# A change to a kernel

A Trainium2 kernel in raw Bass. Each change is traced through the code before it is run; then its result is given, and at the end why.

## The inputs

From the reference program:

~~~python
kernel_name = 'mk_gnn_preln_d1_gnn_r8_46fd88'
~~~

The reference program's inputs, by name, type and shape:

~~~text
x: float32 [12500, 160]
src: int32 [412500]
dst: int32 [412500]
edge_attr_10: float32 [412500, 10]
edge_attr_4: float32 [412500, 4]
node_vec1: float32 [12500, 1]
L0_gnn_W_si0: float32 [64, 64]
L0_gnn_W_si1: float32 [32, 32]
L0_gnn_W_l1_0: float32 [64, 64]
L0_gnn_W_l1_1: float32 [32, 32]
L0_gnn_W_l2_00: float32 [64, 64]
L0_gnn_W_l2_10: float32 [32, 64]
L0_gnn_W_l2_01: float32 [64, 32]
L0_gnn_W_l2_11: float32 [32, 32]
L0_gnn_W_fc1: float32 [10, 100]
L0_gnn_W_fc2: float32 [100, 192]
~~~

## The kernel

This version passes the check below. Parts that the changes do not touch are left out, as marked.

~~~python
import numpy as np
import concourse.bass as bass
from concourse import mybir
from contextlib import ExitStack
NODES, EDGES = 12500, 412500
C = 160
G = 4
WIN = 8
GE = G * 128
SPAN = 64
NRAW = 21
def plan(n_nodes, n_edges):
    nt = -(-n_nodes // 128)
    nt = -(-nt // 14) * 14
    ng = -(-n_edges // GE)
    return nt, ng
def reach(n_nodes, n_edges):
    nt, ng = plan(n_nodes, n_edges)
    out = []
    for j in range(nt):
        p = min(128 * (j + 1) / n_nodes, 1.0)
        end = int(np.ceil(p * n_edges / 128 + 5.5 * np.sqrt(n_edges * p * (1 - p)) / 128)) + 2
        out.append(max(min(end, G * ng), min(SPAN, G * ng)))
    return out
def due(n_nodes, n_edges):
    ready = []
    for e in reach(n_nodes, n_edges):
        ready.append(max(-(-e // G), ready[-1] + 5 if ready else 0))
    return ready
def raws(n_nodes, n_edges):
    nt, ng = plan(n_nodes, n_edges)
    ready = due(n_nodes, n_edges)
    free = [ready[j] + 6 for j in range(nt - 1) if ready[j + 1] - ready[j] >= 8 and ready[j] + 13 < ng]
    n = min(NRAW, len(free) // 3)
    return [(free[i * len(free) // n], free[i * len(free) // n] + 6) for i in range(n)]
def build(nc, a, n_nodes, n_edges):
    f32, i32, f32r = mybir.dt.float32, mybir.dt.int32, mybir.dt.float32r
    ALU = mybir.AluOpType
    ACT = mybir.ActivationFunctionType
    AX = mybir.AxisListType
    NT, NG = plan(n_nodes, n_edges)
    NP = NT * 128
    NB = 6
    LC = 7
    NCUT = min(4, NG)
    BC = 14
    EC = 12
    NEC = -(-NG // EC)
    REL = float(np.sqrt(2.0) / np.sqrt(10.0) / 10.0)
    C32 = float(1.0 / np.sqrt(32.0))
    EPS = 1e-5
    ZW = 608
    LAST = -(-n_edges // 128) - (NG - 1) * G
    ends = reach(n_nodes, n_edges)
    ready = due(n_nodes, n_edges)
    RAW = raws(n_nodes, n_edges)
    NR = len(RAW)
    NRB = 7
    CR = C + 1
    raw_of = {g: r for r, (k, g) in enumerate(RAW)}
    NCH = SPAN // 16
    ROWS = max(NG * G, SPAN) * WIN
    KB = -(-NG * G // 128)
    T = nc.dram_tensor("l_table", [NP, C], f32).ap()
    A = nc.dram_tensor("s_sums", [NP, 4, C], f32).ap()
    W = nc.dram_tensor("raw_rows", [max(NR, 1), 128, G * CR], f32).ap()
    B = nc.dram_tensor("s_tiles", [(ROWS + 1) * 8 * C], f32).ap()
    ctx = ExitStack()
    with ctx:
        def sb(name, shape, dt=f32):
            return ctx.enter_context(nc.sbuf_tensor(name, shape, dt))
        def pb(name):
            return ctx.enter_context(nc.psum_tensor(name, [128, 512], f32))
        def sem(name):
            return ctx.enter_context(nc.semaphore(name))
# ... lines 76 to 82 left out
        ident = sb("ident", [128, 128])
        iota = sb("iota", [128, 128])
        step8 = sb("step8", [128, 1])
        bl = sb("bl", [128, 704])
# ... lines 87 to 97 left out
        H = sb("H", [128, 2, 4 * C])
        hta = sb("hta", [128, 2, 512])
# ... lines 100 to 107 left out
        NY, NQ, NS = NB * G * C, 2 * G * 2 * C, 2 * G * 4 * WIN
        R = sb("R", [128, max(NY + NQ + NS, 2 * NG * G)])
        Y = R[:, 0:NY].rearrange("p (b t c) -> p b t c", b=NB, t=G)
        P = R[:, NY:NY + NQ].rearrange("p (b t c) -> p b t c", b=2, t=G)
        S = R[:, NY + NQ:NY + NQ + NS].rearrange("p (b t c) -> p b t c", b=2, t=G)
# ... lines 113 to 117 left out
        E = sb("E", [128, 3, 2 * C])
        NZ = 2 * NCH * 448
        ZD = sb("ZD", [128, NZ + 2 * NCH * 128])
        Z = ZD[:, 0:NZ].rearrange("p (b k c) -> p b k c", b=2, k=NCH)
        D = ZD[:, NZ:NZ + 2 * NCH * 128].rearrange("p (b k c) -> p b k c", b=2, k=NCH)
# ... lines 123 to 130 left out
        zz = sb("zz", [128, 2, ZW])
        zt = sb("zt", [128, 5, 128])
        os = sb("os", [128, 2, C])
        bank = [pb(f"bank{i}") for i in range(8)]
# ... lines 135 to 137 left out
        V, PE, AC, SP, PL = nc.vector, nc.tensor, nc.scalar, nc.sync, nc.gpsimd
        NLC = NT // LC
        NQ = -(-NT // 4)
        NBC = NT // BC
# ... lines 142 to 172 left out
        def link(ins):
            chain[0] += 1
            ins.then_inc(s_dv, 1)
            V.wait_ge(s_dv, chain[0])
        SP.dma_start(src_raw[:, :], a["src_raw"]).then_inc(s_sr, 16)
        xv = a["xp"].rearrange("(j p) c -> p j c", p=128)
        def load_x(c):
            SP.dma_start(x[:, c * LC:(c + 1) * LC, :], xv[:, c * LC:(c + 1) * LC, :]).then_inc(s_x[c], 16)
        XC = min(NLC, 8)
# ... lines 182 to 184 left out
        NPAD = 0
# ... lines 186 to 191 left out
        NW = 0
# ... lines 193 to 212 left out
        def map_weights():
            V.wait_ge(s_w, NW)
            three = bl[:, 0:3 * C].rearrange("p (b c) -> p b c", c=C)
            V.tensor_scalar(three[:, :, 0:64], three[:, :, 0:64], 0.125, None, ALU.mult)
            V.tensor_scalar(three[:, :, 64:C], three[:, :, 64:C], C32, None, ALU.mult)
            V.tensor_scalar(bl[:, 480:608], bl[:, 480:608], 0.125, None, ALU.mult)
            V.tensor_scalar(bl[:, 608:704], bl[:, 608:704], C32, None, ALU.mult).then_inc(s_pw, 1)
# ... lines 220 to 232 left out
        def deviations(c):
            k = slice(c * BC, (c + 1) * BC)
            V.wait_ge(s_sq, c + 1)
            link(V.reciprocal(tq[:, 2, k], tq[:, 1, k]))
            link(V.tensor_tensor(tq[:, 2, k], tq[:, 2, k], tq[:, 0, k], ALU.mult))
            link(V.tensor_tensor(tq[:, 2, k], tq[:, 2, k], tq[:, 1, k], ALU.add))
            link(V.tensor_scalar(tq[:, 2, k], tq[:, 2, k], 0.5, None, ALU.mult))
            link(V.reciprocal(rs[:, k], tq[:, 2, k]))
            V.tensor_tensor(nb[:, k], nm[:, k], rs[:, k], ALU.mult)
            V.tensor_tensor(ar[:, k], av[:, k], rs[:, k], ALU.mult).then_inc(s_ar, 1)
        def root(c):
            k = slice(c * BC, (c + 1) * BC)
            AC.wait_ge(s_var, c + 1)
            AC.activation(tq[:, 1, k], tq[:, 0, k], ACT.Sqrt).then_inc(s_sq, 1)
        def blocks(q):
            return range(4 * q, min(4 * q + 4, NT))
        fourth = [j for j in range(NT) if j % 4 == 3]
        others = [j for j in range(NT) if j % 4 != 3]
        def centre(j):
            q, b = divmod(j, 4)
            AC.wait_ge(s_nm, j // LC + 1)
            if q >= 2:
                AC.wait_ge(s_tp, 2 * q - 2)
            AC.activation(H[:, q % 2, b * C:(b + 1) * C], x[:, j, :], ACT.Relu, bias=nm[:, j:j + 1]).then_inc(s_hn, 1)
        def centre_fourth(q):
            j = 4 * q + 3
            if j >= NT:
                return
            V.wait_ge(s_nm, j // LC + 1)
            if q >= 2:
                V.wait_ge(s_tp, 2 * q - 2)
            V.tensor_scalar(H[:, q % 2, 3 * C:4 * C], x[:, j, :], mv[:, j, 0:1], 0.0, ALU.subtract,
                            ALU.max).then_inc(s_hp, 1)
        def rows_out(q):
            return 5 * q + (0, 1, 2, 4, 5)[len(blocks(q))]
# ... lines 268 to 285 left out
        def keep_fifth(q):
            AC.wait_ge(s_tp, 2 * q + 2)
            if q >= 2:
                AC.wait_ge(s_lp, 2 * q - 2)
            AC.activation(htb[:, q % 2, :], bank[2 + q % 2][:, 0:128], ACT.Copy).then_inc(s_hb, 1)
        def keep_wide(q):
            V.wait_ge(s_tp, 2 * q + 1)
            if q >= 2:
                V.wait_ge(s_lp, 2 * q - 2)
            V.tensor_copy(hta[:, q % 2, :], bank[q % 2][:, 0:512]).then_inc(s_ha, 1)
# ... lines 296 to 387 left out
        def main_weights():
            V.wait_ge(s_w1, NW1)
            V.tensor_tensor(pw[:, :, :], pw[:, :, :], psc[:, :, :], ALU.mult).then_inc(s_pw, 1)
            V.wait_ge(s_b, 48)
            V.tensor_scalar(pos[:, :, :], pos[:, :, :].bitcast(i32), step8[:, 0:1], None, ALU.add).then_inc(s_pos, 1)
# ... lines 393 to 414 left out
        def raw_store(r):
            SP.wait_ge(s_rg[r % NRB], 64 * (r // NRB + 1))
            SP.dma_start(W[r, :, :], ring[:, r % NRB, :, :].rearrange("p t c -> p (t c)")).then_inc(s_rs[r % NRB], 16)
# ... lines 418 to 429 left out
        def raw_kept(e):
            for b in range(min(NRB, NR)):
                e.wait_ge(s_rs[b], 16 * ((NR - b + NRB - 1) // NRB))
# ... lines 433 to 442 left out
        s_z = [sem("s_z0"), sem("s_z1")]
        s_zn = sem("s_zn")
        s_D = sem("s_D")
        s_pl = sem("s_pl")
        s_zv = sem("s_zv")
        s_t4 = sem("s_t4")
        s_v4 = sem("s_v4")
        s_t5 = sem("s_t5")
        s_v5 = sem("s_v5")
        s_zo = sem("s_zo")
# ... lines 453 to 456 left out
        L = NT - 1
        PAIR = ready[L] >= NG and ends[L] == G * NG and NG - 5 <= ready[L - 1] <= NG - 3 and ready[L - 2] + 5 <= NG - 3
        lead = [max(ready[L - 2] + 4, -(-(ends[L] - SPAN + 16 * (c + 1)) // G)) for c in range(NCH)]
        def apart(j, placed):
            return PAIR and placed and j == L
        def home(j, placed):
            return bank[0] if apart(j, placed) else bank[7]
        def turned(j, placed, q):
            if apart(j, placed):
                return hta[:, 1, q * 128:(q + 1) * 128] if q < 4 else htb[:, 1, :]
            return zt[:, q, :]
        def load_chunk(e, c, part):
            o = ((ends[L] - SPAN) * WIN + 128 * c) * 8 * C
            r = B[o:o + 128 * 8 * C].rearrange("(p k c) -> p k c", k=4, c=2 * C)
            d = B[o + 3 * C + 64:o + 3 * C + 64 + 128 * 8 * C].rearrange("(p x) -> p x", x=8 * C)[:, 0:3 * (2 * C + 32)]
            z = Z[:, L % 2, c, :]
            if part == 0:
                e.dma_start(z[:, 0:C], r[:, 0, 0:C]).then_inc(s_zc[c], 16)
            if part == 1:
                e.dma_start(z[:, C:C + 192].rearrange("p (k c) -> p k c", k=3), r[:, 1:4, C:C + 64]).then_inc(s_zc[c], 16)
            if part == 2:
                e.dma_start(z[:, C + 192:448].rearrange("p (k c) -> p k c", k=3),
                            d.rearrange("p (k c) -> p k c", k=3)[:, :, 0:32]).then_inc(s_zc[c], 16)
        def place_chunk(c):
            PE.wait_ge(s_zc[c], 48)
            if c == 0:
                PE.wait_ge(s_D, L + 1)
            m = PE.matmul(bank[0][:, 0:448], D[:, L % 2, c, :], Z[:, L % 2, c, :], start=c == 0, stop=c == NCH - 1)
            if c == NCH - 1:
                m.then_inc(s_pl, 1)
        def load_tiles(j):
            if j == 0:
                raw_kept(SP)
                for b in range(3):
                    SP.wait_ge(s_T[b], 16 * ((NQ + 2 - b) // 3))
            if j >= 2:
                SP.wait_ge(s_pl, j - 1)
            r0 = (ends[j] - SPAN if ends[j] > SPAN else 0) * WIN
            for c in range(NCH):
                o = (r0 + 128 * c) * 8 * C
                r = B[o:o + 128 * 8 * C].rearrange("(p k c) -> p k c", k=4, c=2 * C)
                d = B[o + 3 * C + 64:o + 3 * C + 64 + 128 * 8 * C].rearrange("(p x) -> p x", x=8 * C)[:, 0:3 * (2 * C + 32)]
                z = Z[:, j % 2, c, :]
                SP.dma_start(z[:, 0:C], r[:, 0, 0:C]).then_inc(s_z[j % 2], 16)
                SP.dma_start(z[:, C:C + 192].rearrange("p (k c) -> p k c", k=3), r[:, 1:4, C:C + 64]
                             ).then_inc(s_z[j % 2], 16)
                SP.dma_start(z[:, C + 192:448].rearrange("p (k c) -> p k c", k=3),
                             d.rearrange("p (k c) -> p k c", k=3)[:, :, 0:32]).then_inc(s_z[j % 2], 16)
        def load_nodes(j):
            z = zz[:, j % 2, :]
            r = A[j * 128:(j + 1) * 128, :, :]
            if j >= 2:
                SP.wait_ge(s_t5, j - 1)
            SP.dma_start(z[:, 160:320], r[:, 0, :]).then_inc(s_z[j % 2], 16)
            SP.dma_start(z[:, 320:512].rearrange("p (k c) -> p k c", k=3), r[:, 1:4, 0:64]).then_inc(s_z[j % 2], 16)
            for k in range(3):
                SP.dma_start(z[:, 512 + 32 * k:544 + 32 * k], r[:, 1 + k, 64 + 32 * k:96 + 32 * k]
                             ).then_inc(s_z[j % 2], 16)
        def places(j, i):
            if j == 0:
                raw_kept(V)
            if j >= 2:
                V.wait_ge(s_pl, j - 1)
            for h in range(2):
                m = V.scalar_tensor_tensor(D[:, j % 2, :, 64 * h:64 * h + 64],
                                           pos[:, j, :].unsqueeze(2).to_broadcast([128, NCH, 64]),
                                           float(-128 * j - 64 * h),
                                           steps[i].unsqueeze(1).to_broadcast([128, NCH, 64]), ALU.add, ALU.is_equal)
            m.then_inc(s_D, 1)
        def place(j, g):
            n = len([r for r, (k, h) in enumerate(RAW) if k + 3 < g])
            if n:
                PE.wait_ge(s_ro, 5 * n)
            PE.wait_ge(s_z[j % 2], 48 * NCH * (j // 2 + 1))
            PE.wait_ge(s_D, j + 1)
            if j:
                PE.wait_ge(s_res, j)
            for c in range(NCH):
                m = PE.matmul(bank[7][:, 0:448], D[:, j % 2, c, :], Z[:, j % 2, c, :], start=c == 0, stop=c == NCH - 1)
            m.then_inc(s_pl, 1)
        def keep_sums(j):
            AC.wait_ge(s_pl, j + 1)
            AC.activation(zz[:, j % 2, 160:ZW], home(j, True)[:, 0:448], ACT.Copy).then_inc(s_zv, 1)
        def norm(j):
            if j >= 2:
                AC.wait_ge(s_t5, j - 1)
            AC.wait_ge(s_ar, NBC)
            AC.activation(zz[:, j % 2, 0:C], x[:, j, :], ACT.Relu, bias=nb[:, j:j + 1],
                          scale=rs[:, j:j + 1]).then_inc(s_zn, 1)
        def turn_four(j, placed):
            if placed:
                PE.wait_ge(s_zv, j + 1)
            else:
                PE.wait_ge(s_z[j % 2], 80 * (j // 2 + 1))
                if j:
                    PE.wait_ge(s_res, j)
            PE.wait_ge(s_zn, j + 1)
            for q in range(4):
                m = PE.transpose(home(j, placed)[:, q * 128:(q + 1) * 128], zz[:, j % 2, q * 128:(q + 1) * 128], ident[:, :])
            m.then_inc(s_t4, 1)
        def keep_four(j, placed):
            AC.wait_ge(s_t4, j + 1)
            to = hta[:, 1, :] if apart(j, placed) else zt[:, 0:4, :].rearrange("p q n -> p (q n)")
            AC.activation(to, home(j, placed)[:, :], ACT.Copy).then_inc(s_v4, 1)
        def turn_last(j, placed):
            PE.wait_ge(s_v4, j + 1)
            PE.transpose(home(j, placed)[0:96, 0:128], zz[:, j % 2, 512:ZW], ident[:, :]).then_inc(s_t5, 1)
        def keep_last(j, placed):
            AC.wait_ge(s_t5, j + 1)
            AC.activation(turned(j, placed, 4)[0:96, :], home(j, placed)[0:96, 0:128], ACT.Copy).then_inc(s_v5, 1)
        def second(j, placed):
            PE.wait_ge(s_v5, j + 1)
            for q in range(5):
                n = 128 if q < 4 else 96
                m = PE.matmul(home(j, placed)[:, 0:C], turned(j, placed, q)[0:n, :], pw[0:n, q, :], start=q == 0,
                              stop=q == 4)
            m.then_inc(s_zo, 1)
        def residual(j, placed):
            V.wait_ge(s_zo, j + 1)
            if j >= 2:
                V.wait_ge(s_st[j % 2], 16 * (j // 2))
            V.scalar_tensor_tensor(os[:, j % 2, :], home(j, placed)[:, 0:C], av[:, j:j + 1], x[:, j, :], ALU.mult,
                                   ALU.add).then_inc(s_res, 1)
        def store_rows(j):
            SP.wait_ge(s_res, j + 1)
            SP.dma_start(a["out"][j * 128:(j + 1) * 128, :], os[:, j % 2, :]).then_inc(s_st[j % 2], 16)
        def after(left, placed):
            for j in range(NT):
# ... lines 585 to 589 left out
                if j and left(j - 1, 6):
                    store_rows(j - 1)
                if left(j, 0):
                    norm(j)
                if placed and left(j, 1):
                    places(j, 0)
                if placed and left(j, 2):
# ... lines 597 to 612 left out
        def last_pair():
            for b in range(2):
                AC.wait_ge(s_out[b], 16 * ((NG - b + 1) // 2))
            load_chunk(AC, NCH - 1, 2)
            load_chunk(SP, NCH - 1, 0)
            load_chunk(SP, NCH - 1, 1)
            norm(L)
            for c in range(NCH - 1):
                if lead[c] + 2 >= NG:
                    place_chunk(c)
            place(L - 1, NG)
            keep_sums(L - 1)
            place_chunk(NCH - 1)
            keep_sums(L)
            for j in (L - 1, L):
                turn_four(j, True)
                keep_four(j, True)
            for j in (L - 1, L):
                turn_last(j, True)
                keep_last(j, True)
            for j in (L - 1, L):
                second(j, True)
                residual(j, True)
                store_rows(j)
            for b in range(2):
                SP.wait_ge(s_st[b], 16 * ((NT - b + 1) // 2))
        def table_there():
            for b in range(3):
                PL.wait_ge(s_T[b], 16 * ((NQ + 2 - b) // 3))
        with nc.If(way == 0):
            s_ea = [sem(f"s_ea{b}") for b in range(3)]
            s_e4 = [sem(f"s_e4{b}") for b in range(2)]
            s_y = [[sem(f"s_y{b}_{u}") for u in range(2)] for b in range(NB)]
            s_ip = sem("s_ip")
            s_h = sem("s_h")
            s_hs = sem("s_hs")
            s_wp = sem("s_wp")
            s_p = sem("s_p")
            s_oh = sem("s_oh")
            s_S = sem("s_S")
            s_o = sem("s_o")
            s_e = sem("s_e")
            s_out = [sem("s_out0"), sem("s_out1")]
            s_rl = [sem("s_rl0"), sem("s_rl1")]
            s_rn = sem("s_rn")
            s_rv = sem("s_rv")
            s_rq = sem("s_rq")
            s_rh = sem("s_rh")
            s_ra = sem("s_ra")
            s_rt = sem("s_rt")
            s_rk = sem("s_rk")
            s_rp = sem("s_rp")
            def at(g, d):
                return [j for j in range(NT) if ready[j] + d == g and not (PAIR and j == L - 1 and d > 1)]
            def tiles(g, u):
                return range(2 * u, min(2 * u + 2, G if g < NG - 1 else LAST))
            def pairs(g):
                return [u for u in range(2) if tiles(g, u)]
            def fetched(g, u):
                return 16 * sum(len(tiles(h, u)) for h in range(g % NB, g + 1, NB) if h not in raw_of)
            def raw_at(g, d):
                return [r for r, (k, h) in enumerate(RAW) if k + d == g]
            table_there()
            for g in range(NG):
# ... lines 677 to 687 left out
            def load_ea(p):
                if 2 * p >= NG:
                    return
                if p >= 3:
                    SP.wait_ge(s_h, p - 2)
                SP.dma_start(ea[:, p % 3, :], a["ea_p"][p, :, :]).then_inc(s_ea[p % 3], 16)
            def load_e4(c):
                n = min(EC, NG - c * EC)
                if c >= 2:
                    SP.wait_ge(s_S, (c - 1) * EC)
                SP.dma_start(e4[:, c % 2, 0:n, :, :],
                             a["e4_t"][:, c * EC * G:(c * EC + n) * G, :].rearrange("p (g t) k -> p g t k", t=G)
                             ).then_inc(s_e4[c % 2], 16)
            def stored(n):
                for b in range(2):
                    if n > b:
                        SP.wait_ge(s_out[b], 16 * ((n - b + 1) // 2))
            def store(g):
                SP.wait_ge(s_e, g + 1)
                if g >= 2:
                    SP.wait_ge(s_out[g % 2], 16 * (g // 2))
                SP.dma_start(B[g * 128 * 2 * C:(g + 1) * 128 * 2 * C].rearrange("(p c) -> p c", c=2 * C), E[:, g % 3, :]
                             ).then_inc(s_out[g % 2], 16)
            def load_raw(r):
                if r >= 2:
                    SP.wait_ge(s_rh, 4 * (r - 1))
                    SP.wait_ge(s_ra, r - 1)
                SP.dma_start(back[:, r % 2, :, :].rearrange("p t c -> p (t c)"), W[r, :, :]).then_inc(s_rl[r % 2], 16)
# ... lines 716 to 721 left out
            for g in range(NG):
                for r in raw_at(g, -6):
                    load_raw(r)
                if g % EC == EC // 2 and 1 <= g // EC and g // EC + 1 < NEC:
                    load_e4(g // EC + 1)
                for j in at(g, 0):
                    stored(g)
                    load_tiles(j)
                store(g)
                if g % 2:
                    load_ea(g // 2 + 4)
                for j in at(g, 6):
                    store_rows(j)
                for c in range(NCH):
                    if PAIR and lead[c] == g:
                        SP.wait_ge(s_pl, L - 1)
                        stored(g)
                        for part in range(3):
                            load_chunk(SP, c, part)
            stored(NG)
            def relu(g):
                if g >= NG:
                    return
                if g >= 4:
                    AC.wait_ge(s_wp, g - 3)
                AC.wait_ge(s_h, g // 2 + 1)
                AC.activation(hs[:, g % 4, :], bank[g % 2][0:100, 0:GE], ACT.Relu, scale=REL).then_inc(s_hs, 1)
            def evac_sum(g):
                AC.wait_ge(s_o, g + 1)
                if g >= 3:
                    AC.wait_ge(s_out[(g - 3) % 2], 16 * ((g - 3) // 2 + 1))
                AC.activation(E[:, g % 3, :], bank[5 + g % 2][:, 0:2 * C], ACT.Copy).then_inc(s_e, 1)
            def raw_root(r):
                AC.wait_ge(s_rv, r + 1)
                AC.activation(rtq[:, 1, :], rtq[:, 0, :], ACT.Sqrt).then_inc(s_rq, 1)
            def raw_centre(r):
                if r:
                    AC.wait_ge(s_rt, 2 * r)
                AC.wait_ge(s_rn, r + 1)
                for t in range(G):
                    AC.activation(H[:, 0, t * C:(t + 1) * C], back[:, r % 2, t, 0:C], ACT.Relu,
                                  bias=rnm[:, t:t + 1]).then_inc(s_rh, 1)
            def raw_wide(r):
                AC.wait_ge(s_rt, 2 * r + 1)
                if r:
                    AC.wait_ge(s_rp, 2 * r)
                AC.activation(hta[:, 0, :], bank[7][:, 0:512], ACT.Copy).then_inc(s_rk, 1)
            def raw_fifth(r):
                AC.wait_ge(s_rt, 2 * r + 2)
                AC.activation(htb[:, 0, :], bank[7][:, 0:128], ACT.Copy).then_inc(s_rk, 1)
            def raw_fore(r):
                g = RAW[r][1]
                y = Y[:, g % NB, :, :]
                AC.wait_ge(s_ra, r + 1)
                AC.wait_ge(s_rp, 2 * r + 1)
                if g >= NB:
                    AC.wait_ge(s_p, 2 * (g - NB) + 2)
                for t in range(2):
                    AC.activation(y[:, t, :], bank[7][:, t * C:(t + 1) * C], ACT.Copy, scale=rar[:, t:t + 1]).then_inc(s_ro, 1)
                AC.activation(y[:, 2, 0:64], bank[7][:, 320:384], ACT.Copy, scale=rar[:, 2:3]).then_inc(s_ro, 1)
            def raw_rear(r):
                g = RAW[r][1]
                y = Y[:, g % NB, :, :]
                AC.wait_ge(s_rp, 2 * r + 2)
                AC.activation(y[:, 2, 64:C], bank[7][:, 0:96], ACT.Copy, scale=rar[:, 2:3]).then_inc(s_ro, 1)
                AC.activation(y[:, 3, :], bank[7][:, 96:256], ACT.Copy, scale=rar[:, 3:4]).then_inc(s_ro, 1)
            for g in range(4):
                relu(g)
            for g in range(NG):
                evac_sum(g)
                if g % 2:
                    relu(g + 3)
                    relu(g + 4)
                for j in at(g, 0):
                    norm(j)
                for j in at(g, 2):
                    keep_sums(j)
                for j in at(g, 3):
                    keep_four(j, True)
                for j in at(g, 4):
                    keep_last(j, True)
                for r in raw_at(g, -1):
                    raw_root(r)
                    raw_centre(r)
                for r in raw_at(g, 0):
                    raw_wide(r)
                for r in raw_at(g, 1):
                    raw_fifth(r)
                for r in raw_at(g, 2):
                    raw_fore(r)
                for r in raw_at(g, 3):
                    raw_rear(r)
            def slot(g, u):
                return (2 * g + u) % 3
            def windows(g, i):
                c, gg = divmod(g, EC)
                if gg == 0:
                    V.wait_ge(s_e4[c % 2], 16 * (c // 2 + 1))
                if g >= 2:
                    V.wait_ge(s_o, g - 1)
                V.tensor_tensor(oh[i], steps[i][:, 0:WIN].unsqueeze(1).to_broadcast([128, G, WIN]),
                                rel[:, g, :].unsqueeze(2).to_broadcast([128, G, WIN]), ALU.is_equal).then_inc(s_oh, 1)
                V.wait_ge(s_oh, g + 1)
                V.tensor_tensor(S[:, g % 2, :, :].rearrange("p t (n k) -> p t n k", k=4),
                                oh[i].unsqueeze(3).to_broadcast([128, G, WIN, 4]),
                                e4[:, c % 2, gg, :, :].unsqueeze(2).to_broadcast([128, G, WIN, 4]),
                                ALU.mult).then_inc(s_S, 1)
# ... lines 829 to 842 left out
            def raw_stats(r):
                V.wait_ge(s_rl[r % 2], 16 * (r // 2 + 1))
                if r:
                    V.wait_ge(s_rh, 4 * r)
                for t in range(G):
                    m = V.bn_stats(rst[:, t, :], back[:, r % 2, t, 0:C])
                link(m)
                for t in range(G):
                    m = V.bn_aggr(rmv[:, t, :], rst[:, t, :])
                link(m)
                V.tensor_scalar(rnm[:, :], rmv[:, :, 0], -1.0, None, ALU.mult).then_inc(s_rn, 1)
                V.tensor_scalar(rtq[:, 0, :], rmv[:, :, 1], EPS, None, ALU.add).then_inc(s_rv, 1)
            def raw_deviations(r):
                V.wait_ge(s_rq, r + 1)
                if r:
                    V.wait_ge(s_ro, 5 * r)
                link(V.reciprocal(rtq[:, 2, :], rtq[:, 1, :]))
                link(V.tensor_tensor(rtq[:, 2, :], rtq[:, 2, :], rtq[:, 0, :], ALU.mult))
                link(V.tensor_tensor(rtq[:, 2, :], rtq[:, 2, :], rtq[:, 1, :], ALU.add))
                link(V.tensor_scalar(rtq[:, 2, :], rtq[:, 2, :], 0.5, None, ALU.mult))
                link(V.reciprocal(rrs[:, :], rtq[:, 2, :]))
                V.tensor_tensor(rar[:, :], back[:, r % 2, :, C], rrs[:, :], ALU.mult).then_inc(s_ra, 1)
            for i in range(3):
                V.tensor_copy(steps[i], iota[:, 0:64]).then_inc(s_ip, 1)
            V.wait_ge(s_ip, 3)
            for g in range(NG):
                V.wait_ge(s_wp, g + 1)
                for u in pairs(g):
                    if u == pairs(g)[-1]:
                        i = slot(g, u)
# ... lines 873 to 888 left out
            def radial(p):
                if 2 * p >= NG:
                    return
                PE.wait_ge(s_ea[p % 3], 16 * (p // 3 + 1))
                for i in range(min(2, NG - 2 * p)):
                    if p:
                        PE.wait_ge(s_hs, 2 * p + i - 1)
                    r = slice(32 * i, 32 * i + 10)
                    m = PE.matmul(bank[i][0:100, 0:GE], w1s[r, :], ea[r, p % 3, :], start=True, stop=True)
                m.then_inc(s_h, 1)
            def weights(g, u):
                PE.wait_ge(s_hs, g + 1)
                if 2 * g + u >= 3:
                    PE.wait_ge(s_p, 2 * g + u - 2)
                b = three[slot(g, u)]
                for t in tiles(g, u):
                    o = t - 2 * u
                    m = PE.matmul(b[:, o * 192:(o + 1) * 192], hs[:, g % 4, t * 128:(t + 1) * 128], w2[:, :], start=True,
                                  stop=True, skip_group_check=True)
                if u == pairs(g)[-1]:
                    m.then_inc(s_wp, 1)
            def sums(g):
                b = bank[5 + g % 2]
                PE.wait_ge(s_S, g + 1)
                if g >= 2:
                    PE.wait_ge(s_e, g - 1)
                PE.wait_ge(s_p, 2 * g + len(pairs(g)))
                for t in range(G):
                    q = slice(32 * t, 32 * t + 32)
                    m = PE.matmul(b[q, 0:2 * C], S[:, g % 2, t, :], P[:, g % 2, t, :], start=True, stop=True)
                m.then_inc(s_o, 1)
            def raw_turn(r):
                k = RAW[r][0]
                PE.wait_ge(s_res, len([j for j in range(NT) if ready[j] + 6 <= k]))
                PE.wait_ge(s_rh, 4 * r + 4)
                for b in range(4):
                    m = PE.transpose(bank[7][:, b * 128:(b + 1) * 128], H[:, 0, b * 128:(b + 1) * 128], ident[:, :])
                m.then_inc(s_rt, 1)
            def raw_turn_fifth(r):
                PE.wait_ge(s_rk, 2 * r + 1)
                PE.transpose(bank[7][:, 0:128], H[:, 0, 512:640], ident[:, :]).then_inc(s_rt, 1)
            def raw_lin_fore(r):
                PE.wait_ge(s_rk, 2 * r + 2)
                for b in range(3):
                    k = slice(b * 128, b * 128 + 128)
                    m = PE.matmul(bank[7][:, k], hta[:, 0, k], bl[:, k], start=True, stop=True, skip_group_check=True)
                m.then_inc(s_rp, 1)
            def raw_lin_rear(r):
                PE.wait_ge(s_ro, 5 * r + 3)
                PE.matmul(bank[7][:, 0:160], hta[:, 0, 384:512], bl[:, 384:544], start=True, stop=False,
                          skip_group_check=True)
                PE.matmul(bank[7][:, 96:256], htb[:, 0, :], bl[:, 544:704], start=False, stop=True,
                          skip_group_check=True).then_inc(s_rp, 1)
            for i in range(6):
                PE.matmul(bank[5][:, 0:512], ident[:, :], x[:, 0:4, 0:128], start=True, stop=True)
            radial(0)
            radial(1)
            PE.wait_ge(s_ip, 3)
            for u in pairs(0):
                weights(0, u)
            for g in range(NG):
                if g + 1 < NG:
                    weights(g + 1, 0)
                if g + 1 < NG and 1 in pairs(g + 1):
                    weights(g + 1, 1)
                sums(g)
                if g % 2:
                    radial(g // 2 + 2)
                for j in at(g, 2):
# ... lines 958 to 962 left out
                for j in at(g, 5):
                    second(j, True)
                for c in range(NCH - 1):
                    if PAIR and g == max(lead[c] + 2, NG - 3):
                        if c == 0:
                            PE.wait_ge(s_hs, NG)
                        place_chunk(c)
# ... lines 970 to 974 left out
                    raw_lin_fore(r)
                for r in raw_at(g, 3):
                    raw_lin_rear(r)
            if PAIR:
                last_pair()
            else:
                after(lambda j, d: ready[j] + d >= NG, True)
        with nc.Else():
# ... lines 983 to 995 left out
            BIG = float(1 << 22)
# ... lines 997 to 1004 left out
            M = Y[:, 1, 0:4, :]
# ... lines 1006 to 1015 left out
            with nc.Fori(0, NG * G) as i:
# ... lines 1017 to 1034 left out
                def flink(ins):
                    n[0] += 1
                    ins.then_inc(f_v, 1)
                    V.wait_ge(f_v, n[0])
# ... lines 1039 to 1077 left out
                for k in range(4):
                    PL.indirect_dma_start(out=A4, out_offset=bass.IndirectOffsetOnAxis(ap=ix[:, 1, k:k + 1], axis=0),
                                          in_=new[:, k, :], in_offset=None, bounds_check=NP * 4 - 1,
                                          oob_is_err=False).then_inc(f_s, 16)
                PL.wait_ge(f_s, four).then_inc(f_r, 1)
                nc.all_engine_barrier()
# ... lines 1084 to 1087 left out
def lay_out(v, n_nodes, n_edges):
    NT, NG = plan(n_nodes, n_edges)
    NP, EP = NT * 128, NG * GE
# ... lines 1091 to 1107 left out
    NR = -(-NG // 2)
# ... lines 1109 to 1121 left out
    bl = np.concatenate([four[128 * b:128 * b + 128, o:e] for b, (o, e) in
                         enumerate(((0, 128), (128, 256), (256, 384), (384, 544), (480, 640)))], axis=1)
# ... lines 1124 to 1148 left out
    KB = -(-NG * G // 128)
    bound = np.zeros((3, KB * 128), np.int32)
    bound[:, :NG * G] = bases, low, high
    RAW = raws(n_nodes, n_edges)
# ... lines 1153 to 1169 left out
def program(nc, arrays, n_nodes, n_edges):
    aps = {k: nc.dram_tensor("in_" + k, list(w.shape), mybir.dt.from_np(w.dtype), kind="ExternalInput").ap()
           for k, w in arrays.items()}
    aps["out"] = nc.dram_tensor("out", [plan(n_nodes, n_edges)[0] * 128, C], mybir.dt.float32,
                                kind="ExternalOutput").ap()
    build(nc, aps, n_nodes, n_edges)
def lay_back(out, n_nodes):
    back = np.concatenate([np.arange(64), (64 + np.arange(96).reshape(3, 32).T).reshape(-1)])
    return np.ascontiguousarray(out[:n_nodes][:, back])
def kernel(**inputs):
    import numpy as _np
    import concourse.bacc as _bacc
    from concourse.bass_utils import run_bass_kernel_spmd as _run
    nc = _bacc.Bacc("TRN2", target_bir_lowering=False, num_devices=1)
    arrays = lay_out({k: _np.asarray(w) for k, w in inputs.items()}, NODES, EDGES)
    program(nc, arrays, NODES, EDGES)
    r = _run(nc, [{"in_" + k: w for k, w in arrays.items()}], core_ids=[0])
    return lay_back(r.results[0]["out"], NODES)
~~~

## The check

Each version is built for the chip and then run in the instruction-level simulator with its race detector on. The run must end, and the outputs must be finite and agree with the reference within bounds. A version can fail by a data race, a semaphore race, a deadlock, NaN or inf, wrong values, a read of memory that it has not written, or a refusal by the build. The simulator fills memory that was never written with NaN and refuses most reads of bytes that still belong to an earlier tile. The race detector takes semaphore waits and drains, with what follows from them, as order. Queue order serves between TensorE's matmuls and transposes, except in the row-tile case below; on another engine it does not order a compute instruction's write after an earlier compute instruction's read, whatever the distance. It also counts as data races, when nothing orders them, two engines on one PSUM bank and 32-partition quadrant, reads included; two matmuls from different row tiles of one tiling mode into one bank and quadrant; and two Pool instructions in which different Q7 cores both read or both write the same 16 partitions, the cores being counted from each operand's start partition. A wait on an engine's compute instruction covers its earlier compute instructions. Most reads of SBUF or PSUM bytes last written under another tensor's name are refused, padding included.

## Change 1, to the kernel above

~~~diff
--- before.py
+++ after.py
@@ -25,7 +25,7 @@
 def due(n_nodes, n_edges):
     ready = []
     for e in reach(n_nodes, n_edges):
-        ready.append(max(-(-e // G), ready[-1] + 5 if ready else 0))
+        ready.append(max(-(-e // G) + 1, ready[-1] + 5 if ready else 0))
     return ready
 def raws(n_nodes, n_edges):
     nt, ng = plan(n_nodes, n_edges)
@@ -443,6 +443,7 @@
         s_z = [sem("s_z0"), sem("s_z1")]
         s_zn = sem("s_zn")
         s_D = sem("s_D")
+        s_q = sem("s_q")
         s_pl = sem("s_pl")
         s_zv = sem("s_zv")
         s_t4 = sem("s_t4")
@@ -457,6 +458,16 @@
         L = NT - 1
         PAIR = ready[L] >= NG and ends[L] == G * NG and NG - 5 <= ready[L - 1] <= NG - 3 and ready[L - 2] + 5 <= NG - 3
         lead = [max(ready[L - 2] + 4, -(-(ends[L] - SPAN + 16 * (c + 1)) // G)) for c in range(NCH)]
+        def inside(j, d):
+            return ready[j] + d < NG and not (PAIR and j == L - 1 and d > 1)
+        def made(j, d, placed):
+            if placed and inside(j, d):
+                return s_q, ready[j] + d + 2
+            return {2: s_pl, 3: s_t4, 4: s_t5, 5: s_zo}[d], len(
+                [i for i in range(j + 1) if not (placed and inside(i, d))])
+        def mark(m, j, d, placed):
+            if not (placed and inside(j, d)):
+                m.then_inc({2: s_pl, 3: s_t4, 4: s_t5, 5: s_zo}[d], 1)
         def apart(j, placed):
             return PAIR and placed and j == L
         def home(j, placed):
@@ -490,7 +501,7 @@
                 for b in range(3):
                     SP.wait_ge(s_T[b], 16 * ((NQ + 2 - b) // 3))
             if j >= 2:
-                SP.wait_ge(s_pl, j - 1)
+                SP.wait_ge(*made(j - 2, 2, True))
             r0 = (ends[j] - SPAN if ends[j] > SPAN else 0) * WIN
             for c in range(NCH):
                 o = (r0 + 128 * c) * 8 * C
@@ -506,7 +517,7 @@
             z = zz[:, j % 2, :]
             r = A[j * 128:(j + 1) * 128, :, :]
             if j >= 2:
-                SP.wait_ge(s_t5, j - 1)
+                SP.wait_ge(*made(j - 2, 4, False))
             SP.dma_start(z[:, 160:320], r[:, 0, :]).then_inc(s_z[j % 2], 16)
             SP.dma_start(z[:, 320:512].rearrange("p (k c) -> p k c", k=3), r[:, 1:4, 0:64]).then_inc(s_z[j % 2], 16)
             for k in range(3):
@@ -516,7 +527,7 @@
             if j == 0:
                 raw_kept(V)
             if j >= 2:
-                V.wait_ge(s_pl, j - 1)
+                V.wait_ge(*made(j - 2, 2, True))
             for h in range(2):
                 m = V.scalar_tensor_tensor(D[:, j % 2, :, 64 * h:64 * h + 64],
                                            pos[:, j, :].unsqueeze(2).to_broadcast([128, NCH, 64]),
@@ -533,13 +544,13 @@
                 PE.wait_ge(s_res, j)
             for c in range(NCH):
                 m = PE.matmul(bank[7][:, 0:448], D[:, j % 2, c, :], Z[:, j % 2, c, :], start=c == 0, stop=c == NCH - 1)
-            m.then_inc(s_pl, 1)
+            mark(m, j, 2, True)
         def keep_sums(j):
-            AC.wait_ge(s_pl, j + 1)
+            AC.wait_ge(*made(j, 2, True))
             AC.activation(zz[:, j % 2, 160:ZW], home(j, True)[:, 0:448], ACT.Copy).then_inc(s_zv, 1)
-        def norm(j):
+        def norm(j, placed):
             if j >= 2:
-                AC.wait_ge(s_t5, j - 1)
+                AC.wait_ge(*made(j - 2, 4, placed))
             AC.wait_ge(s_ar, NBC)
             AC.activation(zz[:, j % 2, 0:C], x[:, j, :], ACT.Relu, bias=nb[:, j:j + 1],
                           scale=rs[:, j:j + 1]).then_inc(s_zn, 1)
@@ -553,16 +564,17 @@
             PE.wait_ge(s_zn, j + 1)
             for q in range(4):
                 m = PE.transpose(home(j, placed)[:, q * 128:(q + 1) * 128], zz[:, j % 2, q * 128:(q + 1) * 128], ident[:, :])
-            m.then_inc(s_t4, 1)
+            mark(m, j, 3, placed)
         def keep_four(j, placed):
-            AC.wait_ge(s_t4, j + 1)
+            AC.wait_ge(*made(j, 3, placed))
             to = hta[:, 1, :] if apart(j, placed) else zt[:, 0:4, :].rearrange("p q n -> p (q n)")
             AC.activation(to, home(j, placed)[:, :], ACT.Copy).then_inc(s_v4, 1)
         def turn_last(j, placed):
             PE.wait_ge(s_v4, j + 1)
-            PE.transpose(home(j, placed)[0:96, 0:128], zz[:, j % 2, 512:ZW], ident[:, :]).then_inc(s_t5, 1)
+            m = PE.transpose(home(j, placed)[0:96, 0:128], zz[:, j % 2, 512:ZW], ident[:, :])
+            mark(m, j, 4, placed)
         def keep_last(j, placed):
-            AC.wait_ge(s_t5, j + 1)
+            AC.wait_ge(*made(j, 4, placed))
             AC.activation(turned(j, placed, 4)[0:96, :], home(j, placed)[0:96, 0:128], ACT.Copy).then_inc(s_v5, 1)
         def second(j, placed):
             PE.wait_ge(s_v5, j + 1)
@@ -570,9 +582,9 @@
                 n = 128 if q < 4 else 96
                 m = PE.matmul(home(j, placed)[:, 0:C], turned(j, placed, q)[0:n, :], pw[0:n, q, :], start=q == 0,
                               stop=q == 4)
-            m.then_inc(s_zo, 1)
+            mark(m, j, 5, placed)
         def residual(j, placed):
-            V.wait_ge(s_zo, j + 1)
+            V.wait_ge(*made(j, 5, placed))
             if j >= 2:
                 V.wait_ge(s_st[j % 2], 16 * (j // 2))
             V.scalar_tensor_tensor(os[:, j % 2, :], home(j, placed)[:, 0:C], av[:, j:j + 1], x[:, j, :], ALU.mult,
@@ -590,7 +602,7 @@
                 if j and left(j - 1, 6):
                     store_rows(j - 1)
                 if left(j, 0):
-                    norm(j)
+                    norm(j, placed)
                 if placed and left(j, 1):
                     places(j, 0)
                 if placed and left(j, 2):
@@ -616,9 +628,9 @@
             load_chunk(AC, NCH - 1, 2)
             load_chunk(SP, NCH - 1, 0)
             load_chunk(SP, NCH - 1, 1)
-            norm(L)
+            norm(L, True)
             for c in range(NCH - 1):
-                if lead[c] + 2 >= NG:
+                if lead[c] + 3 >= NG - 1:
                     place_chunk(c)
             place(L - 1, NG)
             keep_sums(L - 1)
@@ -645,12 +657,11 @@
             s_y = [[sem(f"s_y{b}_{u}") for u in range(2)] for b in range(NB)]
             s_ip = sem("s_ip")
             s_h = sem("s_h")
+            s_end = sem("s_end")
             s_hs = sem("s_hs")
-            s_wp = sem("s_wp")
             s_p = sem("s_p")
             s_oh = sem("s_oh")
             s_S = sem("s_S")
-            s_o = sem("s_o")
             s_e = sem("s_e")
             s_out = [sem("s_out0"), sem("s_out1")]
             s_rl = [sem("s_rl0"), sem("s_rl1")]
@@ -659,9 +670,7 @@
             s_rq = sem("s_rq")
             s_rh = sem("s_rh")
             s_ra = sem("s_ra")
-            s_rt = sem("s_rt")
             s_rk = sem("s_rk")
-            s_rp = sem("s_rp")
             def at(g, d):
                 return [j for j in range(NT) if ready[j] + d == g and not (PAIR and j == L - 1 and d > 1)]
             def tiles(g, u):
@@ -670,6 +679,8 @@
                 return [u for u in range(2) if tiles(g, u)]
             def fetched(g, u):
                 return 16 * sum(len(tiles(h, u)) for h in range(g % NB, g + 1, NB) if h not in raw_of)
+            def layer(p):
+                return (s_h, p + 1) if p < 2 else (s_q, 2 * p - 1)
             def raw_at(g, d):
                 return [r for r, (k, h) in enumerate(RAW) if k + d == g]
             table_there()
@@ -689,7 +700,7 @@
                 if 2 * p >= NG:
                     return
                 if p >= 3:
-                    SP.wait_ge(s_h, p - 2)
+                    SP.wait_ge(*layer(p - 3))
                 SP.dma_start(ea[:, p % 3, :], a["ea_p"][p, :, :]).then_inc(s_ea[p % 3], 16)
             def load_e4(c):
                 n = min(EC, NG - c * EC)
@@ -725,7 +736,7 @@
                 if g % EC == EC // 2 and 1 <= g // EC and g // EC + 1 < NEC:
                     load_e4(g // EC + 1)
                 for j in at(g, 0):
-                    stored(g)
+                    stored(g - 1)
                     load_tiles(j)
                 store(g)
                 if g % 2:
@@ -734,7 +745,7 @@
                     store_rows(j)
                 for c in range(NCH):
                     if PAIR and lead[c] == g:
-                        SP.wait_ge(s_pl, L - 1)
+                        SP.wait_ge(*made(L - 2, 2, True))
                         stored(g)
                         for part in range(3):
                             load_chunk(SP, c, part)
@@ -743,11 +754,14 @@
                 if g >= NG:
                     return
                 if g >= 4:
-                    AC.wait_ge(s_wp, g - 3)
-                AC.wait_ge(s_h, g // 2 + 1)
+                    AC.wait_ge(s_q, g - 3)
+                AC.wait_ge(*layer(g // 2))
                 AC.activation(hs[:, g % 4, :], bank[g % 2][0:100, 0:GE], ACT.Relu, scale=REL).then_inc(s_hs, 1)
             def evac_sum(g):
-                AC.wait_ge(s_o, g + 1)
+                if g < NG - 1:
+                    AC.wait_ge(s_q, g + 3)
+                else:
+                    AC.wait_ge(s_end, 1)
                 if g >= 3:
                     AC.wait_ge(s_out[(g - 3) % 2], 16 * ((g - 3) // 2 + 1))
                 AC.activation(E[:, g % 3, :], bank[5 + g % 2][:, 0:2 * C], ACT.Copy).then_inc(s_e, 1)
@@ -756,24 +770,22 @@
                 AC.activation(rtq[:, 1, :], rtq[:, 0, :], ACT.Sqrt).then_inc(s_rq, 1)
             def raw_centre(r):
                 if r:
-                    AC.wait_ge(s_rt, 2 * r)
+                    AC.wait_ge(s_q, RAW[r - 1][0] + 3)
                 AC.wait_ge(s_rn, r + 1)
                 for t in range(G):
                     AC.activation(H[:, 0, t * C:(t + 1) * C], back[:, r % 2, t, 0:C], ACT.Relu,
                                   bias=rnm[:, t:t + 1]).then_inc(s_rh, 1)
             def raw_wide(r):
-                AC.wait_ge(s_rt, 2 * r + 1)
-                if r:
-                    AC.wait_ge(s_rp, 2 * r)
+                AC.wait_ge(s_q, RAW[r][0] + 2)
                 AC.activation(hta[:, 0, :], bank[7][:, 0:512], ACT.Copy).then_inc(s_rk, 1)
             def raw_fifth(r):
-                AC.wait_ge(s_rt, 2 * r + 2)
+                AC.wait_ge(s_q, RAW[r][0] + 3)
                 AC.activation(htb[:, 0, :], bank[7][:, 0:128], ACT.Copy).then_inc(s_rk, 1)
             def raw_fore(r):
                 g = RAW[r][1]
                 y = Y[:, g % NB, :, :]
                 AC.wait_ge(s_ra, r + 1)
-                AC.wait_ge(s_rp, 2 * r + 1)
+                AC.wait_ge(s_q, RAW[r][0] + 4)
                 if g >= NB:
                     AC.wait_ge(s_p, 2 * (g - NB) + 2)
                 for t in range(2):
@@ -782,43 +794,43 @@
             def raw_rear(r):
                 g = RAW[r][1]
                 y = Y[:, g % NB, :, :]
-                AC.wait_ge(s_rp, 2 * r + 2)
+                AC.wait_ge(s_q, RAW[r][0] + 5)
                 AC.activation(y[:, 2, 64:C], bank[7][:, 0:96], ACT.Copy, scale=rar[:, 2:3]).then_inc(s_ro, 1)
                 AC.activation(y[:, 3, :], bank[7][:, 96:256], ACT.Copy, scale=rar[:, 3:4]).then_inc(s_ro, 1)
             for g in range(4):
                 relu(g)
             for g in range(NG):
-                evac_sum(g)
-                if g % 2:
-                    relu(g + 3)
-                    relu(g + 4)
-                for j in at(g, 0):
-                    norm(j)
                 for j in at(g, 2):
                     keep_sums(j)
                 for j in at(g, 3):
                     keep_four(j, True)
                 for j in at(g, 4):
                     keep_last(j, True)
-                for r in raw_at(g, -1):
-                    raw_root(r)
-                    raw_centre(r)
                 for r in raw_at(g, 0):
                     raw_wide(r)
                 for r in raw_at(g, 1):
                     raw_fifth(r)
                 for r in raw_at(g, 2):
                     raw_fore(r)
+                if g:
+                    evac_sum(g - 1)
+                if g % 2:
+                    relu(g + 3)
+                    relu(g + 4)
+                for j in at(g, 0):
+                    norm(j, True)
+                for r in raw_at(g, -1):
+                    raw_root(r)
+                    raw_centre(r)
                 for r in raw_at(g, 3):
                     raw_rear(r)
+            evac_sum(NG - 1)
             def slot(g, u):
                 return (2 * g + u) % 3
             def windows(g, i):
                 c, gg = divmod(g, EC)
                 if gg == 0:
                     V.wait_ge(s_e4[c % 2], 16 * (c // 2 + 1))
-                if g >= 2:
-                    V.wait_ge(s_o, g - 1)
                 V.tensor_tensor(oh[i], steps[i][:, 0:WIN].unsqueeze(1).to_broadcast([128, G, WIN]),
                                 rel[:, g, :].unsqueeze(2).to_broadcast([128, G, WIN]), ALU.is_equal).then_inc(s_oh, 1)
                 V.wait_ge(s_oh, g + 1)
@@ -866,7 +878,7 @@
                 V.tensor_copy(steps[i], iota[:, 0:64]).then_inc(s_ip, 1)
             V.wait_ge(s_ip, 3)
             for g in range(NG):
-                V.wait_ge(s_wp, g + 1)
+                V.wait_ge(s_q, g + 1)
                 for u in pairs(g):
                     if u == pairs(g)[-1]:
                         i = slot(g, u)
@@ -905,8 +917,7 @@
                     o = t - 2 * u
                     m = PE.matmul(b[:, o * 192:(o + 1) * 192], hs[:, g % 4, t * 128:(t + 1) * 128], w2[:, :], start=True,
                                   stop=True, skip_group_check=True)
-                if u == pairs(g)[-1]:
-                    m.then_inc(s_wp, 1)
+                return m
             def sums(g):
                 b = bank[5 + g % 2]
                 PE.wait_ge(s_S, g + 1)
@@ -916,42 +927,40 @@
                 for t in range(G):
                     q = slice(32 * t, 32 * t + 32)
                     m = PE.matmul(b[q, 0:2 * C], S[:, g % 2, t, :], P[:, g % 2, t, :], start=True, stop=True)
-                m.then_inc(s_o, 1)
+                return m
             def raw_turn(r):
                 k = RAW[r][0]
                 PE.wait_ge(s_res, len([j for j in range(NT) if ready[j] + 6 <= k]))
                 PE.wait_ge(s_rh, 4 * r + 4)
                 for b in range(4):
-                    m = PE.transpose(bank[7][:, b * 128:(b + 1) * 128], H[:, 0, b * 128:(b + 1) * 128], ident[:, :])
-                m.then_inc(s_rt, 1)
+                    PE.transpose(bank[7][:, b * 128:(b + 1) * 128], H[:, 0, b * 128:(b + 1) * 128], ident[:, :])
             def raw_turn_fifth(r):
                 PE.wait_ge(s_rk, 2 * r + 1)
-                PE.transpose(bank[7][:, 0:128], H[:, 0, 512:640], ident[:, :]).then_inc(s_rt, 1)
+                PE.transpose(bank[7][:, 0:128], H[:, 0, 512:640], ident[:, :])
             def raw_lin_fore(r):
                 PE.wait_ge(s_rk, 2 * r + 2)
                 for b in range(3):
                     k = slice(b * 128, b * 128 + 128)
-                    m = PE.matmul(bank[7][:, k], hta[:, 0, k], bl[:, k], start=True, stop=True, skip_group_check=True)
-                m.then_inc(s_rp, 1)
+                    PE.matmul(bank[7][:, k], hta[:, 0, k], bl[:, k], start=True, stop=True, skip_group_check=True)
             def raw_lin_rear(r):
                 PE.wait_ge(s_ro, 5 * r + 3)
                 PE.matmul(bank[7][:, 0:160], hta[:, 0, 384:512], bl[:, 384:544], start=True, stop=False,
                           skip_group_check=True)
                 PE.matmul(bank[7][:, 96:256], htb[:, 0, :], bl[:, 544:704], start=False, stop=True,
-                          skip_group_check=True).then_inc(s_rp, 1)
+                          skip_group_check=True)
             for i in range(6):
                 PE.matmul(bank[5][:, 0:512], ident[:, :], x[:, 0:4, 0:128], start=True, stop=True)
             radial(0)
             radial(1)
             PE.wait_ge(s_ip, 3)
             for u in pairs(0):
-                weights(0, u)
+                m = weights(0, u)
+            m.then_inc(s_q, 1)
             for g in range(NG):
-                if g + 1 < NG:
+                if g + 1 < NG and len(pairs(g + 1)) == 2:
                     weights(g + 1, 0)
-                if g + 1 < NG and 1 in pairs(g + 1):
-                    weights(g + 1, 1)
-                sums(g)
+                if 1 <= g < NG - 1:
+                    sums(g - 1)
                 if g % 2:
                     radial(g // 2 + 2)
                 for j in at(g, 2):
@@ -963,7 +972,7 @@
                 for j in at(g, 5):
                     second(j, True)
                 for c in range(NCH - 1):
-                    if PAIR and g == max(lead[c] + 2, NG - 3):
+                    if PAIR and g == max(lead[c] + 3, NG - 3) and g < NG - 1:
                         if c == 0:
                             PE.wait_ge(s_hs, NG)
                         place_chunk(c)
@@ -975,6 +984,12 @@
                     raw_lin_fore(r)
                 for r in raw_at(g, 3):
                     raw_lin_rear(r)
+                if g + 1 < NG:
+                    m = weights(g + 1, pairs(g + 1)[-1])
+                else:
+                    m = sums(g - 1)
+                m.then_inc(s_q, 1)
+            sums(NG - 1).then_inc(s_end, 1)
             if PAIR:
                 last_pair()
             else:
~~~

### Trace

**1. Hunks in order.**
- `due`: each `ready` one group later.
- New semaphore `s_q`; helpers `inside`, `made`, `mark`.
- `load_tiles`, `load_nodes`, `places`, `place`, `keep_sums`, `norm`, `turn_*`, `keep_*`, `second`, `residual`: waits on `s_pl`/`s_t4`/`s_t5`/`s_zo` become `made(...)`, increments become `mark(...)`; bank 7, bank 0, `zz`, `zt`, `Z`, `D`.
- `last_pair`: chunk test becomes `lead[c] + 3 >= NG - 1`.
- `s_wp`, `s_o`, `s_rt`, `s_rp` go; `s_end` comes; `layer(p)` is added.
- SP: `stored(g - 1)` before `load_tiles`; `layer` in `load_ea`.
- - AC: keeps and raw copies, all but `raw_rear`, come before `evac_sum(g - 1)`.
- V: waits `s_q >= g + 1`; `windows` loses its `s_o` wait.
- PE: `sums` lags by one group; the last `weights` moves to the end of the iteration and carries `s_q`; the chunk test uses `lead[c] + 3` and `g < NG - 1`.

**2. Constants.** NT = 98, NG = 806, LAST = 3, so group 805 still has two pairs. Ends: j=94: 3142, j=95: 3174, j=96: 3206, j=97: 3224. New `ready`: 787, 795, 803, 808 (old 786, 794, 802, 807). PAIR: 808 >= 806, 801 <= 803 <= 803, 800 <= 803, so it stays true. `lead` = max(799, 790 + 4(c+1)) = 799, 799, 802, 806.

**3. The meaning of `s_q`.** It is 1 after `weights(0, ·)` and g+2 after PE iteration g. Iteration 805 marks `sums(804)`, giving 807. `made(j, d)` for an inside tile is `ready[j] + d + 2`, the end of PE iteration ready+d, so j=95, d=2 gives 799 and iteration 797 gives 799. All increments come from PE, and matmuls complete in program order by the Trainium skill's TensorE page. Closed.

**4. Does V overwrite `S[:, g % 2]` or P before `sums(g-2)` is done?** `sums(g-2)` is issued in PE iteration g-1, whose end gives g+1, and V waits `V.wait_ge(s_q, g + 1)`. For g=2, `sums(0)` is in iteration 1 and s_q becomes 3. The removed `s_o` wait is covered.

**5. Does the lagged loop turn in steady state?** PE iteration g=101 does `weights(102, 0)` (s_p >= 202, products of group 100), then `sums(100)` (s_S 101, s_p 202, s_e 99), `radial(52)` (s_hs 103 and 104), and `weights(102, 1)` (s_p >= 203, the first product of group 101). V iteration 101 waits s_q 102, the end of PE iteration 100. `evac_sum(98)` runs in AC iteration 99 on s_q 101. `relu(103)` runs in AC iteration 99, on s_q 100 and `layer(51)` = 101. All these precede PE 101. Closed.

**6. AC, SP, raw.** `layer(p)`: radial(p) is in iteration 2p-3, so s_q is 2p-1, as coded. `raw_wide` waits k+2, the end of the iteration of `raw_turn`, and `raw_fifth` k+3, `raw_fore` k+4, `raw_rear` k+5 follow likewise. The dropped `s_rp` wait on `hta` lies in the past of s_q k+2. The raw calls on PE are partly left out; the printed waits fit k to k+3.

`load_tiles(96)` at g=803 waits `stored(802)`, groups 0 to 801; ceil(3206/4) = 802 groups. A store into the same parity is issued only after the earlier one has its full 16. Closed.

**7. Counts in the tail.** j=96 is outside for d>1, so `made` gives s_pl, s_t4, s_t5 and s_zo 1 for j=96 and 2 for j=97. `place_chunk(3)` adds the second s_pl. Chunk 2: max(805, 803) = 805 fails `g < NG - 1`, and 805 >= 805 sends it to `last_pair`. Chunks 0 and 1: max(802, 803) = 803, so they run in PE iteration 803. Each chunk is placed once.

**8. Can PE iteration 803 finish?** Its order is `weights(804, 0)`, `sums(802)`, `radial(403)` (returns at once), then `place_chunk(0)`, and only after that `weights(804, 1)` with the increment to s_q 805.

`place_chunk(0)` waits for three things:
- `s_hs` 806: `relu(805)` is in AC iteration 801 and needs s_q 803. Met.
- `s_zc[0]` 48: SP loads at g=799 after `store(799)`, which needs s_e 800, AC iteration 800, s_q 802. Met.
- `PE.wait_ge(s_D, L + 1)`: 98 increments, one for each tile, hence both `places(96)` and `places(97)`.

**9. When does V issue `places(96)`?** The call in V's loop is left out. Its stage is readable: `after` takes up what the loop leaves with `if placed and left(j, 1): places(j, 0)`, where `left` is `ready[j] + d >= NG`, so the stage is d=1. `at` keeps j=L-1 for d up to 1, in agreement. So `places(96)` belongs to V iteration 803 + 1 = 804.

V iteration 804 opens with `V.wait_ge(s_q, g + 1)`, s_q >= 805. That value is the increment at the end of PE iteration 803. PE 803 waits for s_D 98, V waits for s_q 805, and each needs the other.

**10. Was the cycle open before?** Before, ready[96] was 802, so `places(96)` was in V iteration 803, which needed s_wp 804 from `weights(803, 1)` in PE iteration 802. Even at ready 803, `s_wp` 805 came from `weights(804, 1)`, issued ahead of `place_chunk`. Two parts of the change meet: `ready` is later by one, and the signal for V has moved behind the chunk. The cycle needs d=1 for the hidden call; with d=0 V iteration 803 would need s_q 804 and the cycle would not exist.

**11. Anything sooner?** `residual(j)` waits s_q ready+7, the end of PE iteration ready+5, which needs only the first product of group ready+5. The old `second` stood behind `sums(ready+5)`, so the hidden call already lies after that group's products. Bank 7 passes hand to hand through s_zv, s_v4, s_v5 and s_res, and steps in a weight bank are protected by s_p. No earlier race was found, and the semaphore count falls.

**12. Weighing.** The cycle in iteration 803 does not depend on timing: once V's call stands at stage 1, PE, V and then AC and SP stop near the end of the edge loop. The forecast is a deadlock. The remaining doubt is the left-out line that calls `places`.

Verdict before the run: it deadlocks (chance of passing: 13 in 100).

### Result

The version deadlocked.

~~~text
DeadlockException: Deadlock detected!
simulate(): machine quiescent with 12 timeline(s) still parked — deadlock:
  Core 0: PE waits for DVE, DVE waits for PE.
  The program has branches, so an instruction said to be still to come may never run.
  Core 0: PE is stuck at I-51573 (Matmult, kernel.py:495): s_D (Sem160) is 97 and must be >= 98. DVE I-35058 (TensorScalarPtr, kernel.py:532) would add 1, but comes 7 instructions after I-35048, where DVE is stuck.
  Core 0: DVE is stuck at I-35048 (EventSemaphore, just before kernel.py:846): s_q (Sem161) is 804 and must be >= 805. PE I-51579 (Matmult, kernel.py:918) would add 1, but comes 4 instructions after I-51573, where PE is stuck; 2 more instructions would add to it.
  Core 0: SP is stuck at I-18012 (EventSemaphore, just before kernel.py:720): s_e (Sem201) is 802 and must be >= 803. ACT I-24167 (Activation, kernel.py:767) would add 1, but comes 1 instruction after I-24166, where ACT is stuck; 3 more instructions would add to it.
  Core 0: ACT is stuck at I-24166 (EventSemaphore, just before kernel.py:767): s_q (Sem161) is 804 and must be >= 805. PE I-51579 (Matmult, kernel.py:918) would add 1, but comes 4 instructions after I-51573, where PE is stuck; 2 more instructions would add to it.
~~~

## Trying a fix

Steps 8 to 10 found it: PE at line 495 in iteration 803 sees `s_D` 97, not 98; DVE opens iteration 804 on `s_q` 804, not 805. The missing increment likely comes in that iteration, so the chunks must follow PE's mark 805: earliest iteration `NG - 2`.

~~~diff
--- before.py
+++ after.py
@@ -973,5 +973,5 @@
                     second(j, True)
                 for c in range(NCH - 1):
-                    if PAIR and g == max(lead[c] + 3, NG - 3) and g < NG - 1:
+                    if PAIR and g == max(lead[c] + 3, NG - 2) and g < NG - 1:
                         if c == 0:
                             PE.wait_ge(s_hs, NG)
~~~

PE iteration 803 now ends with `s_q` 805, so V can enter 804 and supply the last `s_D`; PE waits for it only in iteration 804. Chunks 0 and 1 run there, chunk 2 stays in `last_pair`, so each is placed once. No count or space changes. The risk is a hidden wait in V's iteration 804, or a race in the tail that the deadlock hid; both look unlikely. Chance of passing: 80 in 100.

The patched version passed the check.

The run confirms that chunks 0 and 1 in iteration 804 end the deadlock; it tested no chip. The patch cures the fault by issuing them one PE iteration later, behind mark 805. Narrowing `PE.wait_ge(s_D, L + 1)` to tile L would be another mend only if the missing increment is that of `places(96)`; if it is that of `places(97)`, the cycle would stay. V's calls of `places` are left out, so the tile is not known. The try inferred the iteration of the increment as well, but the pass bears it out: in V's iteration 805 it would need mark 806, which PE issues behind the chunks.

## Why change 1 failed

The rule comes from the code: a wait ahead of PE's mark must not need an increment that V issues only after its own wait for that mark. `s_D` counts all tiles, though the chunk reads only `D[:, L % 2, c, :]`. Before the change, V's signal came from `weights`, issued ahead of the chunk.

A chip would hang too. The cycle lies in real semaphore waits, and the Trainium skill's page on hangs lists unsatisfiable waits as a cause (not run).

The trace in hindsight. Steps 8 and 9 decided it, and the counts of steps 2 and 8 hold when recounted: NG 806, `ready` 787, 795, 803, 808, `lead` 799, 799, 802, 806, and `relu(805)` on `layer(402)` = 803.

Step 9 inferred the stage of a left-out call from `left(j, 1)`. The first result confirms the cycle, with one `s_D` increment missing, but does not name its tile. At 97, `s_D` lacks only one of `places(96)` and `places(97)`, so step 9's choice of `places(96)` is not proven. So step 10's claim that the cycle "would not exist" with d=0 is not proven: that depends on where the left-out `places(97)` stands. Step 6's raw part also rests on left-out calls; the patched version keeps those waits and passes.

To carry over. When a change moves a completion signal later in its engine's order, as to the end of a loop iteration, check every wait of that engine that is now ahead of it. Include cumulative counts that cover more tiles than the instruction reads, and ask whether their last increment needs that signal.
